# A change to a kernel

A Trainium2 kernel in raw Bass. Each change is traced through the code before it is run; then its result is given, and at the end why.

## The inputs

From the reference program:

~~~python
kernel_name = 'mk_vit_tower_postln_d2_tok_img768_r4_66b065'
~~~

The reference program's inputs, by name, type and shape:

~~~text
x: float32 [32, 3, 84, 84]
L0_tok_conv_w: float32 [192, 3, 16, 16]
L0_tok_conv_b: float32 [192]
L0_tok_pos_table: float32 [1024, 192]
L0_attn_Wq: float32 [192, 48]
L0_attn_Wkv: float32 [192, 384]
L0_attn_Wproj: float32 [192, 192]
L0_attn_bproj: float32 [192]
L0_ffn_Wg: float32 [192, 8]
L0_ffn_W1: float32 [8, 192, 768]
L0_ffn_b1: float32 [8, 768]
L0_ffn_W2: float32 [8, 768, 192]
L0_ffn_b2: float32 [8, 192]
L1_attn_Wq: float32 [192, 384]
L1_attn_Wk: float32 [192, 384]
L1_attn_Wv: float32 [192, 192]
L1_attn_lambda_p: float32 [12, 1, 1]
L1_attn_Wo: float32 [192, 192]
L1_attn_bo: float32 [192]
L1_ffn_Wg: float32 [8, 192]
L1_ffn_bg: float32 [8]
L1_ffn_Wqkv: float32 [576, 192]
L1_ffn_bqkv: float32 [576]
L1_ffn_Wproj: float32 [192, 192]
L1_ffn_bproj: float32 [192]
L1_ffn_A: float32 [8, 16, 192]
L1_ffn_ba: float32 [8, 16]
L1_ffn_Bm: float32 [8, 576, 16]
L1_ffn_bb: float32 [8, 576]
~~~

## The kernel

This version passes the check below. Parts that the changes do not touch are left out, as marked.

~~~python
from contextlib import ExitStack
import concourse.bass as bass
from concourse import mybir
F32 = mybir.dt.float32
F32R = mybir.dt.float32r
I32 = mybir.dt.int32
ALU = mybir.AluOpType
ACT = mybir.ActivationFunctionType
AX = mybir.AxisListType
B, CIN, IMG, PATCH = 32, 3, 84, 16
SIDE = 32
NB = IMG // PATCH
N = NB * NB
T = B * N
C = 192
CA, CB = 128, C - 128
KP = CIN * PATCH * PATCH
KCH = KP // 128
TT = (T + 127) // 128
TP = TT * 128
PAIRS = (TT + 1) // 2
IG = 4
G = B // IG
GT = IG * N
HALF = T // 2
EPS = 1e-5
E, HID = 8, 768
# ... lines 28 to 33 left out
WBUF, XBUF, YBUF = 4, 4, 3
TAILR = 80
WCOLS = HID + HC * C
H0, D0 = 8, 24
HG0 = H0 // 2
CH = HG0 * D0
KV = 2 * 128 + C
H1, D1 = 12, 16
HQ = 4
R = 16
ADAPT = 2.0
CONSTS = [("ident", 128), ("mask1", HQ), ("expert_rows", 128), ("iota8", E)]
MOEC = [("tri", 128), ("every", 128), ("iota128", 128), ("thr", THR), ("before", (E + 1) * E * THR), ("over", E),
        ("iota_blk", NBLK), ("ids", 2 * PICKS), ("spare_row", NBLK)]
W0A = [("wkv0", KV), ("wq0", 128), ("wp0", 2 * C), ("wg0", E)]
W0B = [("wkv0", KV), ("wq0", 128), ("bp0", C), ("wg0", E), ("b2", C)]
W1A = [("wq1", 2 * C), ("wk1", 2 * C), ("wv1", C), ("wo1", C), ("lam", H1), ("wa2", 128),
       ("wqkv", 3 * C), ("wg2", E), ("wbm", 3 * C), ("wp2", C)]
W1B = [("wq1", 2 * C), ("wk1", 2 * C), ("wv1", C), ("wo1", C), ("wg2", E), ("wa2", 128), ("wqkv", 3 * C), ("wp2", C)]
def rows(t):
    return min(128, T - 128 * t)
def view(ap, dims):
    return bass.AP(tensor=ap.tensor, offset=ap.offset, ap=[list(ap.ap[0])] + [list(d) for d in dims])
def build(nc, io):
    with ExitStack() as ctx:
        def sb(name, shape, dt=F32, scope=ctx):
            return scope.enter_context(nc.sbuf_tensor(name, shape, dt))
        def sem(name):
            return ctx.enter_context(nc.semaphore(name))
        ps = ctx.enter_context(nc.psum_tensor("ps", [128, 8, 512], F32))
        consts = sb("consts", [128, sum(w for _, w in CONSTS)])
        w0a, w0b = (sb(n, [r, sum(w for _, w in cols)]) for n, r, cols in (("w0a", 128, W0A), ("w0b", CB + 1, W0B)))
        w1a, w1b = (sb(n, [r, sum(w for _, w in cols)]) for n, r, cols in (("w1a", 128, W1A), ("w1b", 104, W1B)))
        def col(pack, cols, name, r0=0, r1=None):
            at = 0
            for n, width in cols:
                if n == name:
                    return pack[r0:r1 if r1 else pack.shape[0], at:at + width]
                at += width
# ... lines 73 to 92 stand in the diff
        wa2a, wa2b = col(w1a, W1A, "wa2"), col(w1b, W1B, "wa2", 0, CB + 1)
        wqkva, wqkvb = col(w1a, W1A, "wqkv"), col(w1b, W1B, "wqkv")
        wbm = col(w1a, W1A, "wbm")
        at_v = sum(w for _, w in W1A[:6]) + 2 * C
        wvg2a = w1a[:, at_v:at_v + C + E]
        wp2a, wp2b = col(w1a, W1A, "wp2"), col(w1b, W1B, "wp2", 0, CB + 1)
# ... lines 99 to 101 left out
        x_tok = sb("x_tok", [128, TT, C])
# ... lines 103 to 107 left out
        xa = sb("xa", [CA, TP])
        xb = sb("xb", [CB + 1, TP])
        xpa = sb("xpa", [CA, 32 * B])
        xpb = sb("xpb", [104, 32 * B])
        gate_w = sb("gate_w", [128, 8, G, E])
        gate_s = sb("gate_s", [128, 6, G])
# ... lines 114 to 121 stand in the diff
        o0 = sb("o0", [128, 2 * T], scope=early)
        s0 = sb("s0", [128, 2, 16, D0], scope=early)
        e0 = sb("e0", [128, 2, 16, D0], scope=early)
        a0T = sb("a0T", [128, 16, 128], scope=early)
        early.close()
# ... lines 127 to 140 left out
        oa = sb("oa", [CA, T], scope=late)
# ... lines 142 to 148 left out
        with ExitStack() as first:
            pat = sb("pat", [128, KCH, T + C], scope=first)
            pos_sel = sb("pos_sel", [N + 1, C + T], scope=first)
# ... lines 152 to 160 left out
        in_row = sb("in_row", [128, PICKS, 128], F32R, scope=ffn)
# ... lines 162 to 171 left out
        xs = sb("xs", [128, XBUF, C], scope=ffn)
        xga = sb("xga", [CA, 2, 128], scope=ffn)
        xgb = sb("xgb", [CB + 1, 2, 128], scope=ffn)
        hid = sb("hid", [128, 2, HID], scope=ffn)
        ys = sb("ys", [128, YBUF, C], scope=ffn)
        y2 = sb("y2", [128, TT, TOPK, C], scope=ffn)
        ffn.close()
        k_bd = sb("k_bd", [128, 3, HQ, T])
# ... lines 180 to 186 stand in the diff
        wlate_in = sem("wlate_in")
        moec_in = sem("moec_in")
        w_in = [sem(f"w_in{b}") for b in range(WBUF)]
        rows_out = sem("rows_out")
        gathered = [sem(f"gathered{b}") for b in range(XBUF)]
# ... lines 192 to 194 left out
        pool_set = sem("pool_set")
        vbd_zero = sem("vbd_zero")
        conv_done = sem("conv_done")
        x0_act, x0_dve = sem("x0_act"), sem("x0_dve")
        xT_ready = sem("xT_ready")
        xa_done, xb_done = sem("xa_done"), sem("xb_done")
        kv_ready = sem("kv_ready")
        kv_act, kv_dve = sem("kv_act"), sem("kv_dve")
        q0_ready = sem("q0_ready")
# ... lines 204 to 208 left out
        proj_ready = sem("proj_ready")
# ... lines 210 to 213 left out
        x_cast, x_split, x_twice = sem("x_cast"), sem("x_split"), sem("x_twice")
# ... lines 215 to 219 left out
        onehot_ready, ids_ready = sem("onehot_ready"), sem("ids_ready")
        from_ready, to_ready, expert_ready = sem("from_ready"), sem("to_ready"), sem("expert_ready")
        blk_gate_ready, slot_gate_ready, slot_gate_done = sem("blk_gate_ready"), sem("slot_gate_ready"), sem("slot_gate_done")
        xs_turned, xg_done = sem("xs_turned"), sem("xg_done")
# ... lines 224 to 228 left out
        v_ready, v_act, v_dve = sem("v_ready"), sem("v_act"), sem("v_dve")
# ... lines 230 to 233 left out
        ce_ready, ha_ready, ha_done, hw_done = sem("ce_ready"), sem("ha_ready"), sem("ha_done"), sem("hw_done")
# ... lines 235 to 237 left out
        def tok_bank(first, t):
            return ps[0:rows(t), first + t // 2, (t % 2) * C:(t % 2) * C + C]
        def spread(dst, src, j):
            whole = 512 // N
            cut = 512 - whole * N
            if j == 0:
                return [(view(dst[:, 0:1], [[32, whole], [1, N]]), view(src[:, 0:1], [[N, whole], [1, N]])),
                        (dst[:, 32 * whole:32 * whole + cut], src[:, whole * N:512])]
            rest = N - cut
            return [(dst[:, 32 * whole + cut:32 * whole + N], src[:, 0:rest]),
                    (view(dst[:, 32 * (whole + 1):32 * (whole + 1) + 1], [[32, B - whole - 1], [1, N]]),
                     view(src[:, rest:rest + 1], [[N, B - whole - 1], [1, N]]))]
        def dense(x):
            return x.rearrange("p (b n) -> p b n", n=N)
        def unpadded(x):
            return view(x[:, 0:1], [[32, B], [1, N]])
        QK_ORDER = [("q", 0), ("k", 0), ("q", 1), ("k", 1), ("k", 2), ("q", 2)]
        def adapted(n):
            return view(hwT[:, 512 * n:512 * n + 1], [[32, B // 2], [1, N]])
# ... lines 257 to 263 left out
        def queries_out(quad):
            par, a = quad // 2, quad % 2
            r = slice(32 * quad, 32 * quad + 32)
            return (q0[r, par, a, :, :].rearrange("p (n b) t -> p n b t", n=2),
# ... lines 268 to 274 stand in the diff
                first = (2 * h + a) * N
                for r in range(4):
                    n0 = (r - first) % 4
                    count = len(range(n0, N, 4))
                    src = ps[32 * h:32 * h + 32, O0_BANK[half], a * N + n0:a * N + n0 + 1]
                    at = 2 * HALF * half + (first + n0) // 4
                    dst = o0[32 * r:32 * r + 32, at:at + 1]
                    pairs.append((view(dst, [[16 * N, 2], [2 * N, B // 4], [1, count]]),
                                  view(src, [[512, 2], [2 * N, B // 4], [4, count]])))
# ... lines 284 to 287 left out
        def _(sp):
# ... lines 289 to 294 left out
            load(consts[:, :], io["consts"], const_in)
            load(w0a[:, :], io["w0a"], w0_in)
            load(w0b[:, :], io["w0b"], w0_in)
# ... lines 298 to 306 left out
            load(w1a[:, :], io["w1a"], wlate_in)
            load(w1b[:, :], io["w1b"], wlate_in)
            for p in range(PAIRS):
                t0, t1 = 2 * p, min(2 * p + 2, TT)
                sp.wait_ge(x_ready, t1)
                n = rows(t0)
                load(io["x_rows"][128 * t0:128 * t0 + n * (t1 - t0), :].rearrange("(t p) c -> p t c", p=n), x_tok[0:n, t0:t1, :], rows_out)
# ... lines 314 to 321 left out
            for p in range(PAIRS):
                for t in range(2 * p, min(2 * p + 2, TT)):
                    for k in range(TOPK):
                        r0 = T * k + 128 * t
                        load(y2[0:rows(t), t, k, :], io["y_rows"][r0:r0 + rows(t), :], y2_in[p])
            for t in range(TT):
                sp.wait_ge(x_ready, 3 * TT + t + 1)
                load(io["out"][128 * t:128 * t + rows(t), :], x_tok[0:rows(t), t, :], out_sent)
            sp.wait_ge(out_sent, 16 * TT)
        @block.gpsimd
        def _(pool):
            count = {}
            def fill(ap, value, s):
                pool.memset(ap, value).then_inc(s, 1)
                count[s] = count.get(s, 0) + 1
                pool.wait_ge(s, count[s])
            fill(xpa[:, :], 0.0, pool_set)
            fill(xpb[:, :], 0.0, pool_set)
            fill(xa[:, T:TP], 0.0, pool_set)
# ... lines 341 to 347 stand in the diff
            fill(xpb[CB:CB + 1, :], 1.0, pool_set)
            def rsqrt(layer):
                for pair in range(PAIRS):
                    ts = slice(2 * pair, min(2 * pair + 2, TT))
                    pool.wait_ge(veps_ready, PAIRS * layer + pair + 1)
                    pool.tensor_tensor(rstd[:, ts], veps[:, ts], neg_half[:, ts], ALU.pow).then_inc(rstd_ready, 1)
                    pool.wait_ge(rstd_ready, PAIRS * layer + pair + 1)
            rsqrt(0)
            fill(xgb[CB:CB + 1, :, :], 1.0, vbd_zero)
            pool.wait_ge(proj_ready, TT)
            fill(v_bd[:, :, :, :], 0.0, vbd_zero)
            fill(p1[:, :, :, :, N:32], 0.0, vbd_zero)
            fill(ob[CB:CB + 1, :], 1.0, vbd_zero)
            fill(hwT[:, :], 0.0, vbd_zero)
            fill(lam[:, :, :, :], 1.0, vbd_zero)
            pool.wait_ge(wqk_cast, 2)
            pool.tensor_tensor(wqk_lo[:, :], wqk1a, wqk_hi[:, :].bitcast(F32), ALU.subtract).then_inc(wqk_split, 1)
            pool.wait_ge(wqk_split, 1)
            pool.tensor_tensor(wqk_tail[CB:128, :], wqk1b, wqk_tail[0:CB, :].bitcast(F32), ALU.subtract).then_inc(wqk_split, 1)
            pool.wait_ge(wqk_split, 2)
            def gather(j):
                b = j % XBUF
                if j >= XBUF:
                    pool.wait_ge(xs_turned, j - XBUF + 1)
                pool.indirect_dma_start(xs[:, b, :], None, io["x_rows"], bass.IndirectOffsetOnAxis(from_row[:, j:j + 1], 0)).then_inc(gathered[b], 16)
# ... lines 373 to 378 left out
            for j in range(XBUF):
                gather(j)
            pool.wait_ge(to_ready, 1)
            for j in range(NBLK):
                if j + XBUF < NBLK:
                    gather(j + XBUF)
                scatter(j)
# ... lines 386 to 397 stand in the diff
        @block.tensor
        def _(pe):
            def keep_busy(bank, n, width=128):
                for _ in range(n):
                    pe.matmul(ps[:, bank, 0:width], ident, w1a[:, 0:width] if width > 128 else ident, start=True, stop=True)
            def to_channels(layer, first):
                spare = {0: None, 1: [7] * 4, 2: [3, 3, 3, 0], 3: [4] * 4}[layer]
                for t in range(TT):
                    n = rows(t)
                    at = 128 * (t % 4)
                    if layer and t % 2 == 0:
                        keep_busy(spare[t // 2], 2)
                    if layer:
                        pe.wait_ge(x_ready, (layer - 1) * TT + t + 1)
# ... lines 412 to 418 stand in the diff
                return view(x[:, 32 * (B // 2) * n:32 * (B // 2) * n + 1], [[32, B // 2], [1, N]])
            for k in range(KCH):
                pe.wait_ge(patch_in[k], 16)
                for t in range(TT):
                    pe.matmul(tok_bank(0, t), pat[:, k, 128 * t:128 * t + rows(t)], pat[:, k, T:],
                              start=(k == 0 and t % 2 == 0), stop=False, skip_group_check=True)
            pe.wait_ge(const_in, 32)
            for t in range(TT):
                pe.matmul(tok_bank(0, t), sel[:, 128 * t:128 * t + rows(t)], posb,
                          start=False, stop=True, skip_group_check=True).then_inc(conv_done, 1)
            to_channels(0, 4)
            pe.wait_ge(w0_in, 32)
            pe.wait_ge(pool_set, PREP)
            for g in range(G):
                half = 1 if GT * (g + 1) <= 512 else 2
                pe.wait_ge(xa_done, half)
                pe.wait_ge(xb_done, half)
# ... lines 436 to 446 stand in the diff
                for j in range(4):
                    mm = pe.transpose(ps[:, 4 + r % 2, 128 * j:128 * j + 128],
                                      a0[:, r % 2, j // 2, 2 * (j % 2):2 * (j % 2) + 2, :, :], ident)
                mm.then_inc(a0T_ready, 1)
            def keys_by_values(r):
                wait(pe, s0_act, r)
                wait(pe, s0_dve, r)
# ... lines 454 to 461 stand in the diff
                if r == 0:
                    pe.wait_ge(q0_act, 1)
                    pe.wait_ge(q0_dve, 1)
                if r == 2:
# ... lines 466 to 472 left out
            pe.wait_ge(kv_act, 4)
            pe.wait_ge(kv_dve, 4)
            for step in range(6):
                if step < 4:
                    keys_by_values(step)
                if step >= 3:
# ... lines 479 to 488 stand in the diff
                else:
                    pe.wait_ge(o0_act, 2)
# ... lines 491 to 498 stand in the diff
                if t in (0, 4):
                    pe.wait_ge(xa_done, 3 if t == 0 else 4)
# ... lines 501 to 507 stand in the diff
                for out, tok in halves:
                    pe.matmul(out, w_hi, x_hi[:, tok], start=True, stop=False)
                    pe.matmul(out, w_hi, x_lo[:, tok], start=False, stop=False)
# ... lines 511 to 517 stand in the diff
            M = lambda t, n: gate_w[0:n, 6, t, :]
            pe.matmul(ps[:, 5, 0:E * (TT - 1)], tri, gate_w[:, 6, 0:TT - 1, :], start=True, stop=False, skip_group_check=True)
            n = rows(TT - 1)
            pe.matmul(ps[:, 5, E * (TT - 1):E * TT], tri[0:n, :], M(TT - 1, n), start=False, stop=False, skip_group_check=True)
            for t in range(TT):
                n = rows(t)
                left = TT - t
                mm = pe.matmul(ps[:, 5, E * (t + 1):E * (TT + 1)].rearrange("p (t e) -> p t e", e=E), every[0:n, :], view(M(t, n), [[0, left], [1, E]]),
                               start=False, stop=(t == TT - 1), skip_group_check=True)
            mm.then_inc(ranks_ready, 1)
            pe.wait_ge(gates_ready, 1)
            for t in range(TT):
                n = rows(t)
                mm = pe.transpose(ps[0:E, t // 4, 128 * (t % 4):128 * (t % 4) + n], gates[0:n, t, :], ident[0:n, 0:n])
            mm.then_inc(gT_ready, 1)
            pe.wait_ge(onehot_ready, 1)
            for i in range(PICKS):
                n = rows(i % TT)
# ... lines 536 to 538 left out
            for i in range(PICKS):
                n = rows(i % TT)
                mm = pe.matmul(ps[:, 7, 0:NBLK], in_row[0:n, i, :].bitcast(F32), blk_gate[0:n, i, :], start=(i == 0), stop=(i == PICKS - 1))
            mm.then_inc(slot_gate_ready, 1)
            def turn_rows(j):
                pe.wait_ge(gathered[j % XBUF], 16 * (j // XBUF + 1))
# ... lines 545 to 551 stand in the diff
                pe.wait_ge(w_in[b], 32 * (j // WBUF + 1))
                if j == 0:
                    pe.wait_ge(gT_done, 1)
                wait(pe, hid_done, j - 1)
                for k in range(HC):
                    out = ps[:, z_bank(j) + k // 4, 128 * (k % 4):128 * (k % 4) + 128]
                    pe.matmul(out, w1t[:, b, 128 * k:128 * k + 128], xga[:, j % 2, :], start=True, stop=False)
                    mm = pe.matmul(out, w1u[0:CB + 1, b, 128 * k:128 * k + 128], xgb[:, j % 2, :], start=False, stop=True)
# ... lines 560 to 572 left out
            def bias_out(p, use):
                pe.wait_ge(*Y_ENDS[use - 2])
                for t in range(2 * p, min(2 * p + 2, TT)):
                    mm = pe.matmul(ps[0:rows(t), Y_BANK[use % 2], C * (t % 2):C * (t % 2) + C], gatesT[:, 128 * t:128 * t + rows(t)], b2r,
                                   start=(t % 2 == 0), stop=True, skip_group_check=True)
# ... lines 578 to 589 left out
            def values(gs, terms, start, stop):
                for g in gs:
                    for n, (x, w) in enumerate(terms):
                        mm = pe.matmul(ps[:, 4 + g // 2, 256 * (g % 2):256 * (g % 2) + C], padded(x, g), w,
                                       start=(start and n == 0 and g % 2 == 0), stop=(stop and n == len(terms) - 1), skip_group_check=True)
                return mm
# ... lines 596 to 601 left out
            def attention(call, slots, wa, wb):
# ... lines 603 to 606 left out
                def scores(g):
                    for bank, slot, row, stack in slots:
                        for i in range(IG):
                            tok = GT * g + N * i
# ... lines 611 to 614 left out
                def turn(g):
# ... lines 616 to 619 left out
                    for b in range(3):
                        mm = pe.transpose(ps[:, 4, 128 * b:128 * b + 128], p1[:, g % 2, b, :, :], ident[:, :])
                    mm.then_inc(p1T_ready, 1)
                def times_v(g):
# ... lines 624 to 627 left out
                    for b in range(3):
                        for i in range(IG):
                            rr = 64 * (b % 2)
                            col = (128 if b == 2 else 0) + N * i
                            mm = pe.matmul(ps[rr:rr + 64, 5, col:col + N], v_bd[:, IG * g + i, b, :],
                                           p1T[:, g % 2, b, 32 * i:32 * i + N], start=True, stop=True)
                    mm.then_inc(o1_ready, 1)
                def project(t):
# ... lines 636 to 638 left out
                    cols = slice(128 * t, 128 * t + rows(t))
                    out = ps[0:rows(t), PROJ_BANKS[t // 2], (t % 2) * C:(t % 2) * C + C]
                    pe.matmul(out, oa[:, cols], wa, start=True, stop=False)
                    pe.matmul(out, ob[:, cols], wb, start=False, stop=True).then_inc(proj_ready, 1)
                for step in range(G + 3):
                    if 2 <= step < G + 2:
                        pe.wait_ge(s1_shifted, G * call + step - 1)
                    if 0 < step < G + 2:
                        keep_busy(2 * (step % 2), 2, 384)
# ... lines 648 to 657 left out
                    if last_group(t) + 4 > G + 2:
                        project(t)
            QK_JOBS = [6, 9]
            to_channels(2, 4)
            pe.wait_ge(xa_done, 6)
# ... lines 663 to 670 stand in the diff
            for n_job, (kind, stack) in enumerate(QK_ORDER):
                at = (2 * C if kind == "k" else 0) + 128 * stack
                cols = slice(at, at + 128)
                if n_job >= 2:
                    pe.wait_ge(qk_act, n_job - 1)
                    pe.wait_ge(qk_dve, n_job - 1)
                split_product(2 * (n_job % 2), wqk_hi[:, cols], wqk_lo[:, cols], wqk_tail[:, cols]).then_inc(qk_ready, 1)
# ... lines 678 to 680 left out
            pe.wait_ge(xb_done, 8)
# ... lines 682 to 684 left out
            for g in range(G):
                pe.matmul(at_group(g, 0, C + E), padded(xpa, g), wvg2a, start=(g % 2 == 0), stop=False, skip_group_check=True)
                mm = pe.matmul(at_group(g, C, C + E), padded(xpb[0:CB + 1], g), wg2b, start=False, stop=True, skip_group_check=True)
            mm.then_inc(logits_ready, 1)
            for n in range(2):
                pe.matmul(ps[:, 2 + n, 0:HALF], wa2a[:, :], half_of(xpa, n), start=True, stop=False)
                pe.matmul(ps[:, 2 + n, 0:HALF], wa2b[:, :], half_of(xpb[0:CB + 1], n), start=False, stop=True).then_inc(ha_ready, 1)
            jobs = [(0, 128), (CA, 128), (2 * CA, 128)]
            def first_term(n_job):
                c0, m = jobs[n_job]
                query_or_key(n_job, m, [(wqkva[:, c0:c0 + m], xpa)], True, False)
            def second_term(n_job):
                c0, m = jobs[n_job]
                query_or_key(n_job, m, [(wqkvb[:, c0:c0 + m], xpb)], False, False)
# ... lines 699 to 703 left out
            pe.wait_ge(ha_done, 2)
            for g in range(G):
                mm = pe.transpose(ps[0:E, 2 + g // 4, 128 * (g % 4):128 * (g % 4) + 128], gates[:, g, :], ident)
            mm.then_inc(gT_ready, 1)
# ... lines 708 to 714 stand in the diff
            pe.wait_ge(hw_done, 2)
            last_term(0)
            values(range(G), [(hwT, wvm)], False, True).then_inc(v_ready, 1)
            for n_job in range(1, 3):
# ... lines 719 to 726 left out
        def _(act):
            def copy(out, in_):
                return act.activation(out, in_, ACT.Copy)
            def channels_out(layer, first):
                for j in range(2):
                    act.wait_ge(xT_ready, layer * TT + (4 if j == 0 else TT))
                    n = 512 if j == 0 else T - 512
                    outs = spread(xpa, ps[:, first + j, :], j) if layer != 1 else []
                    if layer == 1:
                        outs.append((xa[:, 512 * j:512 * j + n], ps[:, first + j, 0:n]))
                    for out, in_ in outs:
                        ins = copy(out, in_)
                    ins.then_inc(xa_done, 1)
            act.wait_ge(conv_done, 4)
            copy(x_tok[:, 2:4, :], ps[:, 1, 0:2 * C]).then_inc(x0_act, 1)
            act.wait_ge(conv_done, 7)
            copy(x_tok[0:rows(6), 6, :], ps[0:rows(6), 3, 0:C]).then_inc(x0_act, 1)
            act.wait_ge(pool_set, PREP)
# ... lines 745 to 755 stand in the diff
            ins.then_inc(q0_act, 1)
            def a0T_out(r):
                act.wait_ge(a0T_ready, r + 1)
                copy(a0T[:, 4 * r:4 * r + 4, :], ps[:, 4 + r % 2, :]).then_inc(a0T_done, 1)
            for r in range(4):
                act.wait_ge(s0_ready, r + 1)
                for h in (2, 3):
                    ins = copy(*heads_out(h, r))
                ins.then_inc(s0_act, 1)
# ... lines 765 to 767 left out
                act.activation(e0[:, r % 2], s0[:, r % 2], ACT.Exp, scale=D0 ** -0.5).then_inc(s0_exp, 1)
            for half in range(2):
                act.wait_ge(o0_ready, half + 1)
                for out, in_ in reorder(2, half) + reorder(3, half):
                    ins = copy(out, in_)
                ins.then_inc(o0_act, 1)
# ... lines 774 to 782 left out
            copy(wqk_hi[:, :], wqk1a).then_inc(wqk_cast, 1)
            copy(wqk_tail[0:CB, :], wqk1b).then_inc(wqk_cast, 1)
            act.wait_ge(gT_ready, 1)
            copy(gatesT[:, 0:512], ps[0:E, 0, 0:512])
            copy(gatesT[:, 512:T], ps[0:E, 1, 0:T - 512]).then_inc(gT_done, 1)
            for j in range(NBLK):
# ... lines 789 to 791 left out
                z = view(ps[:, z_bank(j), 0:1], [[1, HID]])
# ... lines 793 to 797 left out
            copy(dense(x_hi[:, :]), unpadded(xpa)).then_inc(x_cast, 1)
            def attention(call, kinds, exps):
                def values_out():
                    act.wait_ge(v_ready, call + 1)
# ... lines 802 to 807 left out
                for n_job, (kind, stack, m) in enumerate(kinds):
# ... lines 809 to 814 left out
                    if kind == "q":
                        copy(qT[0:m, stack, HALF:T], src).then_inc(qk_act, 1)
                    else:
                        for h in range(HQ):
                            mm = act.activation(k_bd[0:m, stack, h, HALF:T], src, ACT.Copy, scale=head_mask1[0:m, h:h + 1])
                        mm.then_inc(qk_act, 1)
                def p1T_out(g):
# ... lines 822 to 824 left out
                    copy(p1T[:, g % 2, :, :], ps[:, 4, 0:384]).then_inc(p1T_done, 1)
                def o_out(g):
                    act.wait_ge(o1_ready, G * call + g + 1)
                    copy(oa[:, GT * g:GT * g + GT], ps[:, 5, 0:GT])
                    copy(ob[0:CB, GT * g:GT * g + GT], ps[0:CB, 5, 128:128 + GT]).then_inc(o1_done, 1)
# ... lines 830 to 840 left out
            for n in range(2):
                act.wait_ge(ha_ready, n + 1)
                copy(adapted(n), ps[:, 2 + n, 0:HALF].rearrange("p (b n) -> p b n", n=N)).then_inc(ha_done, 1)
            act.wait_ge(gT_ready, 2)
            copy(xpb[96:104, 0:512], ps[0:E, 2, :]).then_inc(gT_done, 1)
            attention(1, [("q", 0, 128), ("k", 0, 128), ("kq", 1, 64)], 12)
        @block.vector
        def _(dve):
            links = [0]
            def link(ins):
                links[0] += 1
                ins.then_inc(dve_chain, 1)
# ... lines 853 to 856 left out
            dve.tensor_copy(x_tok[:, 0:2, :], ps[:, 0, 0:2 * C]).then_inc(x0_dve, 1)
            dve.wait_ge(conv_done, 6)
            dve.tensor_copy(x_tok[:, 4:6, :], ps[:, 2, 0:2 * C]).then_inc(x0_dve, 1)
            def channels_out(layer, first):
# ... lines 861 to 867 stand in the diff
            dve.wait_ge(pool_set, PREP)
# ... lines 869 to 879 stand in the diff
            ins.then_inc(q0_dve, 1)
            def shift0(r):
                dve.wait_ge(s0_ready, r + 1)
                for h in (0, 1):
                    ins = dve.tensor_copy(*heads_out(h, r))
                ins.then_inc(s0_dve, 1)
# ... lines 886 to 888 left out
                dve.tensor_tensor(s0[:, r % 2], s0[:, r % 2], over(st0[:, 0, :], D0), ALU.subtract).then_inc(s0_shifted, 1)
            def norm0(r):
# ... lines 891 to 894 left out
                for gg in range(2):
                    part = e0[:, r % 2].rearrange("p (g a i) e -> p g i a e", i=IG, g=2)[:, gg]
                    inv = st0[:, 2, :].rearrange("p (g a i) -> p g i a", i=IG, g=2)[:, gg]
                    ins = dve.tensor_tensor(a0[:, r % 2, gg, :, :, 0:D0], part, over(inv, D0), ALU.mult)
                ins.then_inc(a0_ready, 1)
# ... lines 900 to 904 left out
            def split_w1(e):
                dve.wait_ge(w1_cast, 2 * (e + 1))
                j = e % 2
                dve.tensor_tensor(w1_lo[:, j, :], w1_raw[:, 0, :], w1_hi[:, j, :].bitcast(F32), ALU.subtract).then_inc(w1_split, 1)
                low = w1_tail[CB:128, j, :]
                dve.tensor_tensor(low, w1_raw[CB:128, 1, :], low.bitcast(F32), ALU.subtract).then_inc(w1_split, 1)
            def split_w2(e):
                dve.wait_ge(w2_cast, 2 * (e + 1))
                j = e % 2
                dve.tensor_tensor(w2_lo[:, j], w2_raw[:, :, 0:CA], w2_hi[:, j].bitcast(F32), ALU.subtract).then_inc(w2_split, 1)
                dve.tensor_tensor(w2_tail[:, j, :, CB:2 * CB], w2_raw[:, :, CA:C], w2_tail[:, j, :, 0:CB].bitcast(F32), ALU.subtract).then_inc(w2_split, 1)
            for half in range(2):
                dve.wait_ge(o0_ready, half + 1)
                for out, in_ in reorder(0, half) + reorder(1, half):
                    ins = dve.tensor_copy(out, in_)
                ins.then_inc(o0_dve, 1)
            def stats_of(layer, pair, first, res):
                t0, t1 = 2 * pair, min(2 * pair + 2, TT)
                n = rows(t0)
# ... lines 924 to 928 left out
                else:
                    dve.wait_ge(proj_ready, (layer - (layer > 1)) * TT + t1)
                    dve.tensor_tensor(h_tok[0:n, t0:t1, :], ps[0:n, first, 0:(t1 - t0) * C].rearrange("p (t c) -> p t c", c=C),
                                      res[0:n, t0:t1, :], ALU.add).then_inc(summed, 1)
                dve.wait_ge(summed, PAIRS * layer + pair + 1)
                for t in range(t0, t1):
                    ins = dve.bn_stats(stats[0:n, t, :], h_tok[0:n, t, :])
                link(ins)
                for t in range(t0, t1):
                    ins = dve.bn_aggr(mv[0:n, t, :], stats[0:n, t, :])
                link(ins)
                dve.tensor_scalar(veps[:, t0:t1], mv[:, t0:t1, 1], EPS, None, ALU.add).then_inc(veps_ready, 1)
            def normalized(layer, pair):
                dve.wait_ge(rstd_ready, PAIRS * layer + pair + 1)
                for t in range(2 * pair, min(2 * pair + 2, TT)):
                    n = rows(t)
                    dve.tensor_scalar(x_tok[0:n, t, :], h_tok[0:n, t, :], mv[0:n, t, 0:1], rstd[0:n, t:t + 1],
                                      ALU.subtract, ALU.mult).then_inc(x_ready, 1)
# ... lines 947 to 949 left out
                    if pair >= 1:
                        normalized(layer, pair - 1)
                normalized(layer, PAIRS - 1)
            layernorm(0, [2, 3, 4, 5], x_tok)
# ... lines 954 to 960 stand in the diff
                S = lambda k: gate_s[:, k, 0:tiles]
                grid = view(iota8[:, 0:1], [[0, tiles], [1, E]])
                dve.wait_ge(logits_ready, n + 1)
                dve.tensor_copy(W(0), src).then_inc(logits_read, 1)
                dve.wait_ge(logits_read, n + 1)
                link(dve.tensor_reduce(S(0), W(0), AX.X, ALU.max))
                dve.tensor_tensor(W(1), W(0), over(S(0), E), ALU.subtract).then_inc(shift_ready, 1)
# ... lines 968 to 990 left out
            link(dve.tensor_tensor(over_cmp[:, :].rearrange("p (e m) -> p e m", m=THR), over(totals, THR), view(thresholds, [[0, E], [1, THR]]), ALU.is_gt))
            link(dve.tensor_tensor(over_part[:, :, :], view(over_cmp[:, :], [[0, E + 1], [1, E * THR]]), before.rearrange("p (i n) -> p i n", i=E + 1), ALU.mult))
            link(dve.tensor_reduce(over_at[:, :], over_part[:, :, :], AX.X, ALU.add))
            link(dve.scalar_tensor_tensor(over_to[:, :], over_at[:, 0:E], 128.0, over_base, ALU.mult, ALU.add))
            link(dve.scalar_tensor_tensor(places[:, 0], rank, 128.0, view(over_to[:, :], [[0, TT], [1, E]]), ALU.is_ge, ALU.mult))
            link(dve.tensor_tensor(places[:, 1], rank, places[:, 0], ALU.add))
            link(dve.tensor_tensor(picked[:, :, :, :], hot, view(places[:, 1, 0, 0:1], [[0, TOPK], [1, TT * E]]).rearrange("p k (t e) -> p k t e", e=E), ALU.mult))
# ... lines 998 to 1003 left out
            link(dve.tensor_tensor(in_blk[:, :, :], over(slots[:, 2, :], NBLK), view(iota_blk, [[0, PICKS], [1, NBLK]]), ALU.is_equal))
            dve.tensor_tensor(blk_ids[:, :, :, :], over(in_blk[:, :, :], 2), view(ids, [[2, PICKS], [0, NBLK], [1, 2]]), ALU.mult)
            dve.tensor_tensor(in_row[:, :, :], over(slots[:, 1, :], 128), view(iota128, [[0, PICKS], [1, 128]]), ALU.is_equal).then_inc(onehot_ready, 1)
            link(dve.tensor_tensor(picked[:, :, :, :], hot, view(gates[:, 0, 0:1], [[0, TOPK], [1, TT * E]]).rearrange("p k (t e) -> p k t e", e=E), ALU.mult))
# ... lines 1008 to 1014 left out
            link(dve.tensor_tensor(blk_cmp[:, :, :], view(over_at[:, 1:E + 1], [[0, NDYN], [1, E]]), over(iota_blk[:, E:NBLK], E), ALU.is_le))
# ... lines 1016 to 1018 left out
            dve.tensor_copy(slot_gate[:, :], ps[:, 7, 0:NBLK]).then_inc(slot_gate_done, 1)
            dve.wait_ge(slot_gate_done, 1)
            dve.wait_ge(vbd_zero, 1)
            def turned(j):
                dve.wait_ge(xs_turned, j + 1)
# ... lines 1024 to 1030 stand in the diff
                if j + 2 < NBLK:
                    turned(j + 2)
                use = y_uses(j)
                dve.wait_ge(y_ready, use + 1)
                if j >= YBUF:
                    dve.wait_ge(scattered[j % YBUF], 16 * (j // YBUF))
                dve.tensor_scalar(ys[:, j % YBUF, :], ps[:, Y_BANK[use % 2], 0:C], slot_gate[:, j:j + 1], None, ALU.mult).then_inc(ys_done, 1)
                if j in B2_AFTER:
                    p = B2_AFTER[j]
                    t0, t1 = 2 * p, min(2 * p + 2, TT)
                    n = rows(t0)
                    dve.wait_ge(y_ready, use + 2)
                    dve.tensor_tensor(x_tok[0:n, t0:t1, :], ps[0:n, Y_BANK[(use + 1) % 2], 0:(t1 - t0) * C].rearrange("p (t c) -> p t c", c=C),
                                      x_tok[0:n, t0:t1, :], ALU.add).then_inc(b2_done, 1)
            layernorm(1, [0, 1, 2, 3], x_tok)
# ... lines 1046 to 1056 stand in the diff
                def values_out():
                    dve.wait_ge(v_ready, call + 1)
                    for i in (0, 1):
                        for h in range(HQ):
                            src = view(ps[32 * i:32 * i + 32, 4, 16 * h:16 * h + 1], [[256, G], [64, 3], [1, 16]])
                            dst = view(v_bd[32 * h:32 * h + 32, i, 0, 16 * h:16 * h + 1], [[IG * C, G], [64, 3], [1, 16]])
                            ins = dve.tensor_copy(dst, src)
                    ins.then_inc(v_dve, 1)
                for n_job, (kind, stack, m) in enumerate(kinds):
# ... lines 1066 to 1068 left out
                    src = ps[0:m, 2 * (n_job % 2), 0:HALF]
                    if kind == "kq":
                        dve.tensor_copy(qT[0:m, stack, 0:HALF], ps[m:2 * m, 2 * (n_job % 2), 0:HALF])
                    if kind == "q":
                        dve.tensor_copy(qT[0:m, stack, 0:HALF], src).then_inc(qk_dve, 1)
                    else:
                        dve.tensor_tensor(k_bd[0:m, stack, :, 0:HALF], view(src, [[0, HQ], [1, HALF]]),
                                          over(head_mask1[0:m, :], HALF), ALU.mult).then_inc(qk_dve, 1)
                def shift(g):
                    n = G * call + g
                    dve.wait_ge(s1_ready, n + 1)
                    first = 2 * (g % 2)
                    if two_sets:
                        parts = [(0, 24, view(ps[:, first, 0:1], [[512, 2], [N, 12], [1, N]]))]
                    else:
                        parts = [(0, 8, view(ps[:, first, 0:1], [[N, 8], [1, N]])), (8, 12, view(ps[:, first + 1, 0:1], [[N, 4], [1, N]]))]
                    for a, b, src in parts:
# ... lines 1086 to 1093 left out
                        ins = dve.tensor_tensor(s, src, over(top2, N), ALU.subtract)
                    ins.then_inc(s1_shifted, 1)
# ... lines 1096 to 1127 left out
            dve.tensor_copy(xpb[96:104, 512:1024], ps[0:E, 3, :]).then_inc(gT_dve, 1)
            for n in range(2):
                dve.wait_ge(ha_done, n + 1)
                dve.wait_ge(ce_ready, n + 1)
                dve.tensor_tensor(adapted(n), adapted(n), ps[:, 2 + n, 0:HALF].rearrange("p (b n) -> p b n", n=N), ALU.mult).then_inc(hw_done, 1)
            attention(1, [("q", 0, 128), ("k", 0, 128), ("kq", 1, 64)], False)
            layernorm(3, PROJ_BANKS, x_tok)
def kernel(**inputs):
# ... lines 1136 to 1141 left out
    tok = np.arange(T)
    row = np.arange(128)
    at = np.arange(NB) * SIDE // NB
# ... lines 1145 to 1158 left out
    wq0 = np.zeros((C, 2, 2, 32), np.float32)
# ... lines 1160 to 1162 left out
    wp0 = np.zeros((4, 32, 2, C), np.float32)
# ... lines 1164 to 1180 left out
    consts = {
# ... lines 1182 to 1221 left out
~~~

## The check

Each version is built for the chip and then run in the instruction-level simulator with its race detector on. The run must end, and the outputs must be finite and agree with the reference within bounds. A version can fail by a data race, a semaphore race, a deadlock, NaN or inf, wrong values, a read of memory that it has not written, or a refusal by the build. The simulator fills memory that was never written with NaN and refuses most reads of bytes that still belong to an earlier tile. The race detector takes semaphore waits and drains, with what follows from them, as order. Queue order serves between TensorE's matmuls and transposes, except in the row-tile case below; on another engine it does not order a compute instruction's write after an earlier compute instruction's read, whatever the distance. It also counts as data races, when nothing orders them, two engines on one PSUM bank and 32-partition quadrant, reads included; two matmuls from different row tiles of one tiling mode into one bank and quadrant; and two Pool instructions in which different Q7 cores both read or both write the same 16 partitions, the cores being counted from each operand's start partition. A wait on an engine's compute instruction covers its earlier compute instructions. Most reads of SBUF or PSUM bytes last written under another tensor's name are refused, padding included.

## Change 1, to the kernel above

~~~diff
--- before.py
+++ after.py
@@ -73,20 +73,20 @@
             raise KeyError(name)
         ident = col(consts, CONSTS, "ident")
         head_mask1 = col(consts, CONSTS, "mask1")
-        expert_rows = col(consts, CONSTS, "expert_rows", 96, 104)
+        expert_rows = col(consts, CONSTS, "expert_rows", 0, 104)
         iota8 = col(consts, CONSTS, "iota8")
         moec = sb("moec", [128, sum(w for _, w in MOEC)])
         tri, every, iota128 = (col(moec, MOEC, n) for n in ("tri", "every", "iota128"))
         thresholds, before, over_base = (col(moec, MOEC, n) for n in ("thr", "before", "over"))
         iota_blk, ids, spare_row = (col(moec, MOEC, n) for n in ("iota_blk", "ids", "spare_row"))
-        wkv0a, wkv0b = col(w0a, W0A, "wkv0"), col(w0b, W0B, "wkv0", 0, CB)
-        wq0a, wq0b = col(w0a, W0A, "wq0"), col(w0b, W0B, "wq0", 0, CB)
+        wkv0a, wkv0b = col(w0a, W0A, "wkv0"), col(w0b, W0B, "wkv0")
+        wq0a, wq0b = col(w0a, W0A, "wq0"), col(w0b, W0B, "wq0")
         wp0 = col(w0a, W0A, "wp0").rearrange("p (s c) -> p s c", s=2)
         bp0 = col(w0b, W0B, "bp0", CB, CB + 1)
-        wg0a, wg0b = col(w0a, W0A, "wg0"), col(w0b, W0B, "wg0", 0, CB)
+        wg0a, wg0b = col(w0a, W0A, "wg0"), col(w0b, W0B, "wg0")
         b2r = col(w0b, W0B, "b2", 0, E)
         wqk1a, wqk1b = w1a[:, 0:4 * C], w1b[0:CB, 0:4 * C]
-        wv1a, wv1b = col(w1a, W1A, "wv1"), col(w1b, W1B, "wv1", 0, CB)
+        wv1a, wv1b = col(w1a, W1A, "wv1"), col(w1b, W1B, "wv1", 0, CB + 1)
         wo1a, wo1b = col(w1a, W1A, "wo1"), col(w1b, W1B, "wo1", 0, CB + 1)
         lam_raw = col(w1a, W1A, "lam")
         wg2b = col(w1b, W1B, "wg2", 0, CB + 1)
@@ -114,8 +114,7 @@
         gates = sb("gates", [128, G, E])
         gatesT = sb("gatesT", [E, T])
         early = ExitStack()
-        k0 = sb("k0", [128, G, 256], scope=early)
-        v0 = sb("v0", [128, G, IG, C], scope=early)
+        kv0 = sb("kv0", [128, G, KV], scope=early)
         q0 = sb("q0", [128, 2, 2, B // 2, N], scope=early)
         st0 = sb("st0", [128, 3, 16], scope=early)
         a0 = sb("a0", [128, 2, 2, IG, 2, 32], scope=early)
@@ -180,7 +179,7 @@
         x_hi = sb("x_hi", [CA, T], F32R)
         x_lo = sb("x_lo", [CA, T], F32R)
         xt_hi = sb("xt_hi", [128, T], F32R)
-        xt_lo = sb("xt_lo", [CB, T], F32R)
+        xt_lo = sb("xt_lo", [CB + 1, T], F32R)
         patch_in = [sem(f"patch_in{k}") for k in range(KCH)]
         const_in = sem("const_in")
         w0_in = sem("w0_in")
@@ -268,7 +267,7 @@
                     view(ps[r, 4, N * par:N * par + 1], [[512, 2], [2 * N, B // 4], [1, N]]))
         def heads_out(h, r):
             return (s0[32 * h:32 * h + 32, r % 2].rearrange("p (j i) e -> p j i e", i=IG),
-                    view(ps[32 * h:32 * h + 32, 0, D0 * h:D0 * h + 1], [[512, 4], [CH, IG], [1, D0]]))
+                    view(ps[32 * h:32 * h + 32, 0, D0 * h:D0 * h + 1], [[CH, 4], [512, IG], [1, D0]]))
         def reorder(h, half):
             pairs = []
             for a in range(2):
@@ -341,7 +340,6 @@
             fill(xb[0:CB, T:TP], 0.0, pool_set)
             fill(a0[:, :, :, :, :, D0:32], 0.0, pool_set)
             fill(q0[:, :, :, :, :], 0.0, pool_set)
-            fill(v0[:, :, :, :], 0.0, pool_set)
             fill(mv[:, :, :], 1.0, pool_set)
             fill(neg_half[:, :], -0.5, pool_set)
             fill(xb[CB:CB + 1, :], 1.0, pool_set)
@@ -386,12 +384,13 @@
             pool.wait_ge(y_ready, y_uses(NBLK - 1) + 1)
             fill(qT[:, :, T:T + 8], 0.0, vbd_zero)
             rsqrt(1)
+            fill(xt_lo[CB:CB + 1, :].bitcast(F32), 0.0, vbd_zero)
             pool.wait_ge(xb_done, 6)
             pool.tensor_copy(dense(xt_hi[CB:128, :]), unpadded(xpb[0:CB, :])).then_inc(x_twice, 1)
             pool.wait_ge(x_twice, 1)
             rsqrt(2)
             rsqrt(3)
-        PREP = 11
+        PREP = 10
         PROJ_BANKS = [6, 7, 6, 7]
         def last_group(t):
             return (128 * t + rows(t) - 1) // GT
@@ -412,7 +411,7 @@
                     else:
                         pe.wait_ge([x0_dve, x0_act][(t // 2) % 2], t // 4 + 1)
                     pe.transpose(ps[:, first + t // 4, at:at + n], x_tok[0:n, t, 0:CA], ident[0:n, 0:n])
-                    pe.transpose(ps[0:CB, first + 2 + t // 4, at:at + n], x_tok[0:n, t, CA:C], ident[0:n, 0:n]).then_inc(xT_ready, 1)
+                    pe.transpose(ps[:, first + 2 + t // 4, at:at + n], x_tok[0:n, t, CB:C], ident[0:n, 0:n]).then_inc(xT_ready, 1)
             def padded(x, g):
                 return x[:, 128 * g:128 * g + 128]
             def half_of(x, n):
@@ -436,11 +435,11 @@
                 if g >= 4:
                     pe.wait_ge([kv_act, kv_dve][g % 2], (g - 4) // 2 + 1)
                 pe.matmul(ps[:, g % 4, 0:KV], padded(xpa, g), wkv0a[:, :], start=True, stop=False)
-                pe.matmul(ps[:, g % 4, 0:KV], padded(xpb[0:CB], g), wkv0b[:, :], start=False, stop=True).then_inc(kv_ready, 1)
+                pe.matmul(ps[:, g % 4, 0:KV], padded(xpb[0:CB + 1], g), wkv0b[:, :], start=False, stop=True).then_inc(kv_ready, 1)
             for n in range(2):
                 out = ps[:, 4 + n, 0:HALF]
                 pe.matmul(out, wq0a, half_of(xpa, n), start=True, stop=False)
-                pe.matmul(out, wq0b, half_of(xpb[0:CB], n), start=False, stop=True).then_inc(q0_ready, 1)
+                pe.matmul(out, wq0b, half_of(xpb[0:CB + 1], n), start=False, stop=True).then_inc(q0_ready, 1)
             def turn_a0(r):
                 pe.wait_ge(a0_ready, r + 1)
                 wait(pe, a0T_done, r - 1)
@@ -454,8 +453,11 @@
                 for gg in range(2):
                     g = 2 * r + gg
                     for a in range(2):
-                        mm = pe.matmul(ps[:, 2 * gg + a, 0:IG * CH], k0[:, g, 128 * a:128 * a + 128],
-                                       v0[:, g, :, CH * a:CH * a + CH], start=True, stop=True)
+                        at = CH * (2 * gg + a)
+                        for i in range(IG):
+                            image = slice(32 * i, 32 * i + N)
+                            mm = pe.matmul(ps[:, i, at:at + CH], kv0[image, g, 128 * a:128 * a + 128],
+                                           kv0[image, g, 256 + CH * a:256 + CH * a + CH], start=True, stop=True)
                 mm.then_inc(s0_ready, 1)
             def by_queries(r):
                 pe.wait_ge(a0T_done, r + 1)
@@ -479,10 +481,15 @@
                     by_queries(step - 3)
                 if 2 <= step:
                     turn_a0(step - 2)
-            keep_busy(2, 6)
+            def project_bias(ts):
+                for t in ts:
+                    pe.matmul(tok_bank(2, t), xb[CB:CB + 1, 0:rows(t)], bp0, start=(t % 2 == 0), stop=False, skip_group_check=True)
+            project_bias(range(0, 4))
             by_queries(3)
-            keep_busy(2, 6)
+            project_bias(range(4, TT))
             for t in range(TT):
+                if t == HALF // 128:
+                    keep_busy(6, 6)
                 if 128 * t + rows(t) <= HALF:
                     pe.wait_ge(o0_act, 1)
                     pe.wait_ge(o0_dve, 1)
@@ -491,8 +498,8 @@
                     pe.wait_ge(o0_dve, 2)
                 n = rows(t)
                 for s in range(2):
-                    pe.matmul(tok_bank(2, t), view(o0[:, 256 * t + s:256 * t + s + 1], [[2, n]]), wp0[:, s, :], start=(s == 0), stop=False)
-                pe.matmul(tok_bank(2, t), xb[CB:CB + 1, 0:n], bp0, start=False, stop=True).then_inc(proj_ready, 1)
+                    mm = pe.matmul(tok_bank(2, t), view(o0[:, 256 * t + s:256 * t + s + 1], [[2, n]]), wp0[:, s, :], start=False, stop=(s == 1), skip_group_check=True)
+                mm.then_inc(proj_ready, 1)
             to_channels(1, 0)
             pe.wait_ge(summed, 4)
             for t in range(TT):
@@ -501,7 +508,7 @@
                     pe.wait_ge(xb_done, 3 if t == 0 else 4)
                 cols = slice(128 * t, 128 * t + 128)
                 pe.matmul(ps[:, 4, E * t:E * t + E], xa[:, cols], wg0a, start=True, stop=False)
-                mm = pe.matmul(ps[:, 4, E * t:E * t + E], xb[0:CB, cols], wg0b, start=False, stop=True)
+                mm = pe.matmul(ps[:, 4, E * t:E * t + E], xb[:, cols], wg0b, start=False, stop=True)
             mm.then_inc(logits_ready, 1)
             def split_product(banks, w_hi, w_lo, w_tail):
                 halves = [(ps[:, banks + n, 0:HALF], slice(n * HALF, (n + 1) * HALF)) for n in range(2)]
@@ -511,7 +518,7 @@
                     pe.matmul(out, w_lo, x_hi[:, tok], start=False, stop=False)
                     pe.matmul(out, w_tail, xt_hi[:, tok], start=False, stop=False)
                 for out, tok in halves:
-                    mm = pe.matmul(out, w_tail[0:CB], xt_lo[:, tok], start=False, stop=True)
+                    mm = pe.matmul(out, w_tail[0:CB + 1], xt_lo[:, tok], start=False, stop=True)
                 return mm
             pe.wait_ge(moec_in, 16)
             pe.wait_ge(picks_ready, 1)
@@ -545,7 +552,7 @@
                 wait(pe, xg_done, 2 * (j - 1))
                 bank = XT_BANK[j % 2]
                 pe.transpose(ps[:, bank, 0:128], xs[:, j % XBUF, 0:CA], ident)
-                pe.transpose(ps[0:CB, bank, 128:256], xs[:, j % XBUF, CA:C], ident).then_inc(xs_turned, 1)
+                pe.transpose(ps[:, bank, 128:256], xs[:, j % XBUF, CB:C], ident).then_inc(xs_turned, 1)
             def block_in(j):
                 b = j % WBUF
                 pe.wait_ge(xg_done, 2 * (j + 1))
@@ -663,8 +670,8 @@
             pe.wait_ge(xb_done, 6)
             pe.wait_ge(summed, 8)
             pe.wait_ge(wlate_in, 32)
-            pe.wait_ge(vbd_zero, 7)
-            values(range(G), [(xpa, wv1a), (xpb[0:CB], wv1b)], True, True).then_inc(v_ready, 1)
+            pe.wait_ge(vbd_zero, 8)
+            values(range(G), [(xpa, wv1a), (xpb[0:CB + 1], wv1b)], True, True).then_inc(v_ready, 1)
             pe.wait_ge(wqk_split, 2)
             pe.wait_ge(x_split, 2)
             pe.wait_ge(x_twice, 1)
@@ -708,7 +715,7 @@
             pe.wait_ge(gT_done, 2)
             pe.wait_ge(gT_dve, 1)
             for n in range(2):
-                pe.matmul(ps[:, 2 + n, 0:HALF], expert_rows, half_of(xpb[96:104], n), start=True, stop=True).then_inc(ce_ready, 1)
+                pe.matmul(ps[:, 2 + n, 0:HALF], expert_rows, half_of(xpb, n), start=True, stop=True).then_inc(ce_ready, 1)
             wvb, wvm = wqkvb[:, 2 * C:], wbm[:, 2 * C:]
             second_term(0)
             values(range(G), [(xpb, wvb)], False, False)
@@ -745,11 +752,7 @@
             channels_out(0, 4)
             for g in range(0, G, 2):
                 act.wait_ge(kv_ready, g + 1)
-                copy(k0[:, g, :], ps[:, g % 4, 0:256])
-                for i in range(IG):
-                    quad = slice(32 * i, 32 * i + 32)
-                    ins = copy(v0[quad, g, i, :], ps[quad, g % 4, 256:KV])
-                ins.then_inc(kv_act, 1)
+                copy(kv0[:, g, :], ps[:, g % 4, 0:KV]).then_inc(kv_act, 1)
             act.wait_ge(q0_ready, 2)
             for quad in (0, 2):
                 ins = copy(*queries_out(quad))
@@ -861,7 +864,7 @@
                 for j in range(2):
                     dve.wait_ge(xT_ready, layer * TT + (4 if j == 0 else TT))
                     n = 512 if j == 0 else T - 512
-                    outs = spread(xpb[0:CB], ps[0:CB, first + 2 + j, :], j)
+                    outs = spread(xpb[0:CB], ps[CB:128, first + 2 + j, :], j)
                     for out, in_ in outs:
                         ins = dve.tensor_copy(out, in_)
                     ins.then_inc(xb_done, 1)
@@ -869,11 +872,7 @@
             channels_out(0, 4)
             for g in range(1, G, 2):
                 dve.wait_ge(kv_ready, g + 1)
-                dve.tensor_copy(k0[:, g, :], ps[:, g % 4, 0:256])
-                for i in range(IG):
-                    quad = slice(32 * i, 32 * i + 32)
-                    ins = dve.tensor_copy(v0[quad, g, i, :], ps[quad, g % 4, 256:KV])
-                ins.then_inc(kv_dve, 1)
+                dve.tensor_copy(kv0[:, g, :], ps[:, g % 4, 0:KV]).then_inc(kv_dve, 1)
             dve.wait_ge(q0_ready, 2)
             for quad in (1, 3):
                 ins = dve.tensor_copy(*queries_out(quad))
@@ -954,7 +953,7 @@
             halves = [slice(0, 512), slice(512, T)]
             for j, cols in enumerate(halves):
                 dve.wait_ge(xT_ready, TT + (4 if j == 0 else TT))
-                dve.tensor_copy(xb[0:CB, cols], ps[0:CB, 2 + j, 0:cols.stop - cols.start]).then_inc(xb_done, 1)
+                dve.tensor_copy(xb[0:CB, cols], ps[CB:128, 2 + j, 0:cols.stop - cols.start]).then_inc(xb_done, 1)
             def gating(n, factor, src):
                 tiles = src.ap[-2][1] if len(src.ap) == 3 else src.ap[1][1] * src.ap[2][1]
                 W = lambda k: gate_w[:, k, 0:tiles, :]
@@ -1024,7 +1023,7 @@
                 wait(dve, z_ready, j - 1)
                 bank = XT_BANK[j % 2]
                 dve.tensor_copy(xga[:, j % 2, :], ps[:, bank, 0:128]).then_inc(xg_done, 1)
-                dve.tensor_copy(xgb[0:CB, j % 2, :], ps[0:CB, bank, 128:256]).then_inc(xg_done, 1)
+                dve.tensor_copy(xgb[0:CB, j % 2, :], ps[CB:128, bank, 128:256]).then_inc(xg_done, 1)
             turned(0)
             turned(1)
             for j in range(NBLK):
@@ -1046,11 +1045,11 @@
             channels_out(2, 4)
             dve.wait_ge(xb_done, 6)
             link(dve.tensor_copy(dense(xt_hi[0:CB, :]), unpadded(xpb[0:CB, :])))
-            dve.tensor_tensor(dense(xt_lo[:, :]), unpadded(xpb[0:CB, :]), dense(xt_hi[0:CB, :].bitcast(F32)), ALU.subtract).then_inc(x_split, 1)
+            dve.tensor_tensor(dense(xt_lo[0:CB, :]), unpadded(xpb[0:CB, :]), dense(xt_hi[0:CB, :].bitcast(F32)), ALU.subtract).then_inc(x_split, 1)
             dve.wait_ge(x_cast, 1)
             dve.tensor_tensor(dense(x_lo[:, :]), unpadded(xpa), dense(x_hi[:, :].bitcast(F32)), ALU.subtract).then_inc(x_split, 1)
             dve.wait_ge(lam_ready, 1)
-            dve.wait_ge(vbd_zero, 7)
+            dve.wait_ge(vbd_zero, 8)
             for bank, slot, h in ((0, 1, 0), (1, 1, 4), (1, 2, 8)):
                 link(dve.tensor_scalar(lam[:, bank, slot, :], lam_exp[:, h:h + HQ], -1.0, None, ALU.mult))
             def attention(call, kinds, two_sets):
~~~

### Trace

**Step 1. The diff, in order.**
- `expert_rows` goes from rows 96:104 to 0:104. `wkv0b`, `wq0b`, `wg0b`, `wv1b` gain row 64.
- `k0` and `v0` become `kv0` [128, 8, 448].
- `xt_lo` grows to 65 rows.
- `heads_out` swaps strides: j by CH, i by 512.
- Pool: the `v0` fill goes, `PREP` becomes 10, and a fill of `xt_lo` row 64 arrives on `vbd_zero`.
- `to_channels` and `turn_rows` transpose columns CB:C into all 128 partitions. Readers take `ps[CB:128]`.
- kv, q0, gate, value and split products run with K=65.
- `keys_by_values` runs 16 matmuls per r, with image i in bank i.
- Projection bias moves ahead, into banks 2 to 5. Filler goes to bank 6.
- `vbd_zero` waits go from 7 to 8.
- The `expert_rows` product runs with K=104.
- kv evacuation becomes one copy per g.

**Step 2. Counts.** Fills on `pool_set` now: xpa, xpb, xa tail, xb tail, a0, q0, mv, neg_half, xb row, xpb row. That is 10, equal to `PREP`. On `vbd_zero`: xgb 1, v_bd 2, p1 3, ob 4, hwT 5, lam 6, qT 7, xt_lo 8. The PE and DVE waits for 8 can be met. Does Pool need either of them first? Its new fill follows `rsqrt(1)`, which needs only layer 1 `veps`, produced before those waits. No cycle.

**Step 3. kv evacuation.** g=0: PE writes bank 0, columns 0:448; ScalarE copies all into `kv0[:, 0]` and increments once. g=1 goes to VectorE, g=7 to VectorE from bank 3. Each semaphore ends at 4, as `pe.wait_ge(kv_act, 4)` and its twin want. At g=4 PE waits `kv_act` 1, which frees bank 0. All of kv0 is written under its own name.

**Step 4. `keys_by_values`.** CH is 4·24=96. For r=0, gg=0, a=0: at=0, and i=0..3 reads partitions 0:25, 32:57, 64:89, 96:121 into banks 0..3. Last: gg=1, a=1, at=288, ending at 384, inside 512. Values start at 256+96a and end at 448. Both operands share their start partition. The pad rows formerly met zero blocks of v0; they are now excluded, so the sum over 25 tokens is the same.

Do different row tiles share a bank? Tile i writes only bank i within the function. Repeated `start=True` clears bits, not data, and each matmul is a complete group.

`heads_out`: j=2gg+a steps 96, i steps 512, plus 24h. This matches `at` and bank i. Quadrants 0,1 go to VectorE and 2,3 to ScalarE, so the readers do not collide.

**Step 5. `project_bias(range(0, 4))`, banks 2 and 3.** Are the reads of the r=3 scores over? At step 5, `turn_a0(3)` waits `a0_ready` 4. That comes from `norm0(3)`, downstream of the shift of s0, which uses all partitions; its waits at lines 886-888 are left out, but the whole of s0 has both engines as producers. The reads precede it. Bank 3 was written from row tile 96 and the bias row sits at partition 64: different row tiles. The same wait orders them, since `a0_ready` 4 follows `s0_ready` 4.

**Step 6. Banks 4 and 5.** `project_bias(range(4, TT))` follows `by_queries(3)`, which waits `a0T_done` 4, so ScalarE has read bank 4 (r=2) and bank 5 (r=3).

Accumulation: t=0 starts and clears bank 2 on all four quadrants; t=1 has `start=False` and overwrites at cleared bits. Both s products then add. Nothing later starts in that bank. t=6 covers 32 rows in bank 5, start true. `proj_ready` still counts 7, and VectorE reads bank 2 only after both of its tiles.

**Step 7. Filler on bank 6.** HALF//128 is 3. By then PE has waited `o0_act` 1 and `o0_dve` 1. Which banks hold o0? The list is not printed. Half 0 cannot share 0-3 with step 3's scores, nor 4 and 5, so it is 6 and 7. Half 1 cannot be 2 and 3, where the passing code projects tiles 0 to 2 before waiting for it. An index per half then points to 0 and 1. On that reading bank 6 has no reader left.

**Step 8. Transposes.** x_tok columns 64:192 give 128 output partitions; channels 128..191 land in 64..127, where `ps[CB:128]` reads. `spread` keeps the partition part of src. The newly written quadrants 2,3 lie in banks that full-height reads already had to leave. `turned` takes `ps[CB:128, bank, 128:256]`, which matches.

**Step 9. K=65 and K=104.** xpb is filled over 104 rows and row 64 is set to 1.0. xb row 64 is 1.0 across TP. w0b has 65 rows and w1b 104, all loaded whole. Row 64 of wkv0, wq0, wg0 and wv1, and rows 0:65 of `expert_rows`, must be zero or a wanted bias; the host packing is left out. The bytes exist and are awaited by the old load waits. `xpb` rows 96:104 are covered by `gT_done` 2 and `gT_dve` 1.

**Step 10. `xt_lo` row 64.** Its bytes lie where ffn tensors were. `rsqrt(1)` waits every layer 1 `veps`, after VectorE's reads of y2; block matmuls ended before by `y_ready`. PE waits `vbd_zero` 8 before `split_product`. VectorE writes only rows 0:CB. The zero multiplies finite low weights at wqk_tail row 64. The fill goes through `bitcast(F32)` and the matmul reads F32R; the Trainium skill does not say whether a producer check exists. Zero needs no rounding.

**Step 11. Moved early tensors.** Early falls from 64192 to 45760 bytes. New q0 and a0 lie at 14336..25024, inside the old v0, which Pool also filled at the start, so no fresh overlap with `pat`. Late fills follow `proj_ready` TT. The waits before the wqk casts are left out.

**Step 12. Weighing.** No printed line yields a fault. The riskiest new access is the bias write into banks 2 and 3, closed by `pe.wait_ge(a0_ready, r + 1)` in `turn_a0(3)`. What remains is the unseen host rows and the F32R fill. The forecast is a pass.

Verdict before the run: it passes the check (chance of passing: 79 in 100).

### Result

The version passed the check. It also gave the right result on a Trainium2 chip.

## Why change 1 passed

A near version failed with a data race:

~~~text
RaceCondition: Single-core race (core 0)
WRITE(in_row) without proper synchronization with prior op WRITE(xt_lo) which is Pool instruction #21, but this WRITE is only synchronized with Pool instructions through #19.
Prior Instruction I-402 :  PL Memset wait:S[vbd_zero]>=1 out=[dt.float32@xt_lo_set+51200:[[800, 1], [1, 800]]] mode=Const constant=0  update:S[vbd_zero]++1
Current Instruction I-3055 : DVE TensorTensor out=[dt.float32r@in_row_set:[[1792, 128], [1, 1792]]] in=[dt.int32@slots_set+14:[[42, 128], [1, 14], [0, 128]], dt.float32@moec_set+256:[[898, 128], [0, 14], [1, 128]]] op=AluOpType.is_equal  update:S[onehot_ready]++1
~~~

From that version to this one:

~~~diff
--- before.py
+++ after.py
@@ -353,5 +353,4 @@
             rsqrt(0)
             fill(xgb[CB:CB + 1, :, :], 1.0, vbd_zero)
-            fill(xt_lo[CB:CB + 1, :].bitcast(F32), 0.0, vbd_zero)
             pool.wait_ge(proj_ready, TT)
             fill(v_bd[:, :, :, :], 0.0, vbd_zero)
@@ -386,4 +385,5 @@
             fill(qT[:, :, T:T + 8], 0.0, vbd_zero)
             rsqrt(1)
+            fill(xt_lo[CB:CB + 1, :].bitcast(F32), 0.0, vbd_zero)
             pool.wait_ge(xb_done, 6)
             pool.tensor_copy(dense(xt_hi[CB:128, :]), unpadded(xpb[0:CB, :])).then_inc(x_twice, 1)
~~~

`xt_lo` now has row 64, and the last `split_product` term reads it, so it needs a zero that survives until then. Its bytes overlap `in_row`: the message reports VectorE's `in_row` write against Pool's `xt_lo` fill. In the near version that fill (I-402) stood before `pool.wait_ge(proj_ready, TT)`. The write I-3055 was ordered only after Pool instructions through #19, while the fill is #21. The rule is the check's: two accesses to the same memory, at least one of them a write, need an order.

This version moves the fill behind `pool.wait_ge(y_ready, y_uses(NBLK - 1) + 1)` and `rsqrt(1)`. The matmul that signals `y_ready` comes after PE's `pe.wait_ge(onehot_ready, 1)` and its `in_row` matmuls, so the write and those reads are over. `rsqrt(1)` also waits for `veps_ready`, which VectorE raises later in its queue than I-3055, and a wait on an engine's compute instruction covers its earlier compute instructions. On the other side, `pe.wait_ge(vbd_zero, 8)` puts the product after the fill, the eighth on that semaphore.

The early place was also likely wrong in value, not only in order: later writes under other names could replace the zero. No run shows that.

The trace in hindsight. The forecast was right. Step 10 decided it: it saw that `xt_lo` lies over ffn tensors and closed the fill with `y_ready` and `rsqrt(1)`, though it did not name `in_row`. Step 2's count of eight `vbd_zero` fills is right. One reason in step 4 is inexact: the old copies filled all 32 rows of `v0[quad, g, i, :]`, so an image's pad rows met copied values, which were zero because the pad columns of `xpa` and `xpb[0:CB]` are zero; the filled zero blocks of `v0` kept different images apart. Its conclusion stands. Step 12 ranked the bias write as the riskiest access; the near run shows the `xt_lo` fill broke when placed early.

Step 7 inferred the o0 banks from an unprinted list. Steps 5 and 9 leaned on left-out lines, and step 10's claim on `y2` rests partly on such lines. The result settles the doubts on the packed host rows and on the fill through `bitcast(F32)`: both were accepted and gave right values in the simulator and on the chip.

To carry over. When a new fill prepares a row of a buffer that shares bytes with an earlier phase's tensors, check that the fill waits for that phase's last writes and reads, and that its reader waits for the raised fill count.
